# A change to a kernel

A Trainium2 kernel in raw Bass for eight cores. Each change is traced through the code before it is run; then its result is given, and at the end why.

## The inputs

From the reference program:

~~~python
kernel_name = 'mk_seq_postln_d1_jaxref_2048_bb01e1'
def setup_inputs(seed: int = 0):
    np.random.seed(seed)
    _w = jnp.asarray
    def _L0_attn_setup():
        import jax, jax.numpy as jnp
        import numpy as np
        D_MODEL = 2048
        N_HEADS = 16
        HEAD_DIM = D_MODEL // N_HEADS
        WINDOW = 256
        G = 16
        LN_EPS = 1e-05
        def _sparse_mask(T, dtype=jnp.float32):
            i = jnp.arange(T)[:, None]
            j = jnp.arange(T)[None, :]
            band = (j <= i) & (j >= i - WINDOW + 1)
            neg = jnp.array(-jnp.inf, dtype)
            mask = jnp.full((G + T, G + T), neg, dtype)
            mask = mask.at[:G, :].set(0.0)
            mask = mask.at[:, :G].set(0.0)
            mask = mask.at[G:, G:].set(jnp.where(band, jnp.array(0.0, dtype), neg))
            return mask
        key = jax.random.key(seed)
        ks = jax.random.split(key, 6)
        B, T, D = (2, 2048, D_MODEL)
        s = 1.0 / np.sqrt(D)
        return {'x': jax.random.normal(ks[0], (B, T, D), jnp.float32), 'global_tokens': jax.random.normal(ks[1], (1, G, D), jnp.float32) * 0.02, 'ln_scale': jnp.ones((D,), jnp.float32), 'ln_bias': jnp.zeros((D,), jnp.float32), 'Wq': jax.random.normal(ks[2], (D, D), jnp.float32) * s, 'Wk': jax.random.normal(ks[3], (D, D), jnp.float32) * s, 'Wv': jax.random.normal(ks[4], (D, D), jnp.float32) * s, 'Wo': jax.random.normal(ks[5], (D, D), jnp.float32) * s}
    _L0_attn_in = _L0_attn_setup()
    def _L0_ffn_setup():
        import jax, jax.numpy as jnp
        import numpy as np
        DIM = 2048
        HID = 5632
        ZERO_POINT = 128.0
        def _qlinear(x, wq, scale):
            W = (wq.astype(jnp.float32) - ZERO_POINT) * scale[:, None]
            return jnp.einsum('bsd,hd->bsh', x, W)
        key = jax.random.key(seed)
        ks = jax.random.split(key, 7)
        B, S = (4, 2048)
        sg = jax.random.uniform(ks[1], (HID,)) * (0.02 / np.sqrt(DIM)) + 0.0001
        su = jax.random.uniform(ks[3], (HID,)) * (0.02 / np.sqrt(DIM)) + 0.0001
        sd = jax.random.uniform(ks[5], (DIM,)) * (0.02 / np.sqrt(HID)) + 0.0001
        return {'x': jax.random.normal(ks[0], (B, S, DIM), dtype=jnp.float32), 'wq_gate': jax.random.randint(ks[2], (HID, DIM), 0, 256, dtype=jnp.int32), 's_gate': sg, 'wq_up': jax.random.randint(ks[4], (HID, DIM), 0, 256, dtype=jnp.int32), 's_up': su, 'wq_down': jax.random.randint(ks[6], (DIM, HID), 0, 256, dtype=jnp.int32), 's_down': sd}
    _L0_ffn_in = _L0_ffn_setup()
    _d = {
        "L0_attn_x": _L0_attn_in["x"],
        "L0_attn_global_tokens": _L0_attn_in["global_tokens"],
        "L0_attn_ln_scale": _L0_attn_in["ln_scale"],
        "L0_attn_ln_bias": _L0_attn_in["ln_bias"],
        "L0_attn_Wq": _L0_attn_in["Wq"],
        "L0_attn_Wk": _L0_attn_in["Wk"],
        "L0_attn_Wv": _L0_attn_in["Wv"],
        "L0_attn_Wo": _L0_attn_in["Wo"],
        "L0_ffn_wq_gate": _L0_ffn_in["wq_gate"],
        "L0_ffn_s_gate": _L0_ffn_in["s_gate"],
        "L0_ffn_wq_up": _L0_ffn_in["wq_up"],
        "L0_ffn_s_up": _L0_ffn_in["s_up"],
        "L0_ffn_wq_down": _L0_ffn_in["wq_down"],
        "L0_ffn_s_down": _L0_ffn_in["s_down"],
    }
    _x0 = _d["L0_attn_x"]
    _d["L0_attn_x"] = jax.random.normal(jax.random.fold_in(jax.random.key(seed), 1), (8, 2048, 2048), dtype=_x0.dtype)
    del _x0
    return _d
~~~

## The kernel

This version passes the check below. Parts that the changes do not touch are left out, as marked.

~~~python
import numpy as np
import ml_dtypes
import concourse.bass as bass
import concourse.mybir as mybir
from concourse.bass_utils import run_bass_kernel_spmd
F32 = mybir.dt.float32
BF16 = mybir.dt.bfloat16
I32 = mybir.dt.int32
AX = mybir.AxisListType
AF = mybir.ActivationFunctionType
ALU = mybir.AluOpType
bfdt = ml_dtypes.bfloat16
D = 2048
T = 2048
NH = 16
HD = 128
G = 16
HID = 5632
NHB = HID // 128
NCK = NHB // 4
WIN = 256
NT = T // 128
NB = T // 512
ND = D // 128
EPS = 1e-5
QSCALE = float(HD) ** -0.5
NEG = -1.0e30
KB = 1024
SW = 400
class Sem:
    def __init__(self, nc, name):
        self.g = nc.semaphore(name)
        self.h = self.g.__enter__()
        self.n = 0
    @property
    def tok(self):
        return (self, self.n)
class Queues:
    def __init__(self, done):
        self.done = done
# ... lines 41 to 49 left out
    def op(self, who, fn, *toks, inc=True):
        need = self._need(who, toks)
        sem = self.done[who] if inc else None
        if sem is not None:
            sem.n += 1
        self.q[who].append((need, fn, sem, 1))
        return (sem, sem.n) if sem is not None else None
    def dma(self, who, sem, out, in_, *toks):
        need = self._need(who, toks)
        sem.n += 16
        self.q[who].append((need, lambda e: e.dma_start(out=out, in_=in_), sem, 16))
        return (sem, sem.n)
    def wait(self, who, *toks):
        self.q[who].append((self._need(who, toks), None, None, 0))
    def emit(self, blk):
        for who, put in (("pe", blk.tensor), ("dve", blk.vector), ("act", blk.scalar),
                         ("sp", blk.sync), ("pool", blk.gpsimd)):
            def body(e, items=self.q[who]):
                for need, fn, sem, k in items:
                    for s, n in need:
                        e.wait_ge(s.h, n)
                    if fn is not None:
                        ins = fn(e)
                        if sem is not None:
                            ins.then_inc(sem.h, k)
            put(body)
def build_nc():
    nc = bass.Bass("TRN2", target_bir_lowering=False)
    x_in = nc.dram_tensor("x", [T, D], F32, kind="ExternalInput").ap()
    g_in = nc.dram_tensor("g", [128, ND * G], F32, kind="ExternalInput").ap()
    lnw_in = nc.dram_tensor("lnw", [128, ND], F32, kind="ExternalInput").ap()
    lnb_in = nc.dram_tensor("lnb", [128, ND], F32, kind="ExternalInput").ap()
    wq_in = nc.dram_tensor("wq", [NH, 128, D], F32, kind="ExternalInput").ap()
    wk_in = nc.dram_tensor("wk", [NH, 128, D], F32, kind="ExternalInput").ap()
    wv_in = nc.dram_tensor("wv", [NH // 2, 128, ND * 256], F32, kind="ExternalInput").ap()
    wo_in = nc.dram_tensor("wo", [4, 128, ND * 512], F32, kind="ExternalInput").ap()
    wg_in = nc.dram_tensor("wg", [NHB, 128, D], I32, kind="ExternalInput").ap()
    wu_in = nc.dram_tensor("wu", [NHB, 128, D], I32, kind="ExternalInput").ap()
    wd_in = nc.dram_tensor("wd", [4, NCK, 128, 2048], I32, kind="ExternalInput").ap()
    sg_in = nc.dram_tensor("sgv", [128, NHB], F32, kind="ExternalInput").ap()
    su_in = nc.dram_tensor("suv", [128, NHB], F32, kind="ExternalInput").ap()
    sd_in = nc.dram_tensor("sdv", [128, D], F32, kind="ExternalInput").ap()
    id_in = nc.dram_tensor("ident", [128, 128], BF16, kind="ExternalInput").ap()
    mk_in = nc.dram_tensor("mask", [128, 256], F32, kind="ExternalInput").ap()
    out_dram = nc.dram_tensor("out", [T, D], F32, kind="ExternalOutput").ap()
    r2_dram = nc.dram_tensor("r2sp", [T, D], F32, kind="Internal").ap()
    ao_dram = nc.dram_tensor("aosp", [NH, 128, T], BF16, kind="Internal").ap()
    v2_dram = nc.dram_tensor("v2sp", [4, 8, 128, 512], F32, kind="Internal").ap()
    def sems(name, n):
        return [Sem(nc, "%s%d" % (name, i)) for i in range(n)]
    s_c = sems("s_c", 4)
    s_g = Sem(nc, "s_g")
    s_sd = Sem(nc, "s_sd")
    s_x = sems("s_x", 4)
    s_wqk = sems("s_wqk", 4)
    s_wv = Sem(nc, "s_wv")
    s_ao = sems("s_ao", 2)
    s_wos = sems("s_wos", 4)
    s_aob = sems("s_aob", 3)
    s_xr = sems("s_xr", 2)
# ... lines 110 to 122 stand in the diff
    def sba(name, cols, dt):
        return outer.enter_context(nc.sbuf_tensor(name, [128, cols], dt))
    ident = sba("identt", 128, BF16)
    lnw = sba("lnwt", ND, F32)
    lnb = sba("lnbt", ND, F32)
    sgt = sba("sgtt", NHB, F32)
    sut = sba("sutt", NHB, F32)
    epsv = sba("epsvt", 1, F32)
    smt = sba("smt", 8 * 32, F32)
    pb = [outer.enter_context(nc.psum_tensor("pb%d" % i, [128, 512], F32)) for i in range(8)]
    base = (nc.sbuf_base + 63) // 64 * 64
    def at(name, cols, dt, off):
        return nc.alloc_sbuf_tensor_at(name, [128, cols], dt, offset=base + off)
    X2, HM, GU, WD, TP, SD = 0, 64 * KB, 152 * KB, 176 * KB, 192 * KB, 196 * KB
    xnfm = at("xnfmt", ND * T, BF16, X2)
    xt = [at("xt%d" % i, D, F32, HM + 8 * KB * i) for i in range(4)]
    n1 = [at("n1t%d" % i, D, BF16, HM + 32 * KB + 4 * KB * i) for i in range(8)]
    wqk = [at("wqkt%d" % i, D, BF16, HM + 64 * KB + 4 * KB * i) for i in range(4)]
    wvt = at("wvt", ND * 256, BF16, WD + 8 * KB)
    qb = [at("qbt%d" % i, T, BF16, GU + (16 - 16 * i) * KB) for i in range(2)]
    kb = [at("kbt%d" % i, T, BF16, GU + (20 - 16 * i) * KB) for i in range(2)]
    vb = [at("vbt%d" % i, NT * 256, BF16, (WD, GU + 8 * KB)[i]) for i in range(2)]
    A0 = HM + 80 * KB
    sm = [at("smx%d" % i, SW, F32, A0 + 1600 * i) for i in range(3)]
    pt = [at("ptt%d" % i, 512, BF16, A0 + 4800 + 1024 * i) for i in range(3)]
    A1 = TP
    pn = [at("pnt%d" % i, 512, BF16, A1 + 1024 * i) for i in range(3)]
    aostg = [at("aostg%d" % i, 512, BF16, A1 + 3072 + 1024 * i) for i in range(2)]
    vg = [at("vgt%d" % i, 256, BF16, A1 + 5120 + 512 * i) for i in range(2)]
    kg = [at("kgt%d" % i, G, BF16, A1 + 6144 + 64 * i) for i in range(2)]
    rsum = [at("rsumt%d" % i, 4, F32, A1 + 6272 + 32 * i) for i in range(3)]
    mask = at("maskt", 256, F32, A1 + 6400)
    g_fm = at("g_fmt", ND * G, BF16, A1 + 7424)
    xn2 = [at("xn2t%d" % p, ND * 1024, BF16, X2 + 32 * KB * p) for p in range(2)]
    hmid = at("hmidt", NHB * 1024, BF16, HM)
    woT = at("woTt", 4 * ND * 512, BF16, HM)
# ... lines 159 to 171 stand in the diff
    def stat_slot(i):
        o = i * 32
        return dict(st=smt[:, o:o + 24], ag=smt[:, o + 24:o + 26], mean=smt[:, o + 24:o + 25],
                    var=smt[:, o + 25:o + 26], sq=smt[:, o + 26:o + 27],
                    rstd=smt[:, o + 27:o + 28], blk=lambda k: smt[:, o + 6 * k:o + 6 * k + 6])
    def rstd_of(sl, *toks):
        t1 = op("dve", lambda e: e.bn_aggr(sl["ag"], sl["st"]), *toks)
        t2 = op("act", lambda e: e.activation(sl["sq"], sl["var"], AF.Sqrt,
                                              bias=epsv[:, 0:1]), t1)
        return op("dve", lambda e: e.reciprocal(sl["rstd"], sl["sq"]), t2)
    def rstd_exp_ln(sl, *toks):
        t1 = op("dve", lambda e: e.bn_aggr(sl["ag"], sl["st"]), *toks)
        t2 = op("act", lambda e: e.activation(sl["sq"], sl["var"], AF.Ln, bias=epsv[:, 0:1]), t1,
                t_eps)
        return op("act", lambda e: e.activation(sl["rstd"], sl["sq"], AF.Exp, scale=-0.5), t2)
    t_id = dma("act", s_c[0], ident[:, :], id_in[:, :])
    dma("act", s_c[1], lnw[:, :], lnw_in[:, :])
    t_ln = dma("act", s_c[1], lnb[:, :], lnb_in[:, :])
    t_mask = dma("act", s_c[2], mask[:, :], mk_in[:, :])
# ... lines 191 to 193 left out
    t_x1 = {}
    t_n1 = {}
    t_n1free = {}
    t_wqk = {}
    t_wqkfree = {}
    t_wv = {}
    t_wvfree = {}
    def load_x1(tt):
        t_x1[tt] = dma("sp", s_x[tt % 4], xt[tt % 4][:, :], x_in[tt * 128:(tt + 1) * 128, :],
                       t_n1.get(tt - 4))
    def wslot(h, q):
        return 2 * (h % 2) + q
    def load_wqk(h, *toks):
        for q, src in ((0, wk_in), (1, wq_in)):
            s = wslot(h, q)
            t_wqk[(h, q)] = dma("pool", s_wqk[s], wqk[s][:, :], src[h],
                                t_wqkfree.get((h - 2, q)), *toks)
    def load_wv(j):
        t_wv[j] = dma("pool", s_wv, wvt[:, :], wv_in[j], t_wvfree.get(j - 1))
# ... lines 213 to 251 stand in the diff
                else:
# ... lines 253 to 274 stand in the diff
    t_v = {}
    t_vg = {}
    t_s = {}
    t_pv = {}
    npj = [0]
    def pj_bank():
        npj[0] += 1
        return (0, 1)[npj[0] % 2]
    def proj_kq(h, q, b):
        w = wqk[wslot(h, q)]
        bank = pj_bank()
        dst = (kb, qb)[q][h % 2]
        for dc in range(ND):
            t1 = op("pe", lambda e, dc=dc: e.matmul(
                pb[bank][:, :], w[:, dc * 128:(dc + 1) * 128],
                xnfm[:, dc * T + b * 512:dc * T + (b + 1) * 512],
                start=(dc == 0), stop=(dc == ND - 1)),
                t_wqk[(h, q)], *t_xn[b].values(), bfree.get(bank), inc=(dc == ND - 1))
            if dc < ND - 1:
                yield 2
        t_wqkfree[(h, q)] = t1
        bfree[bank] = t_kq[(h, q, b)] = op("act", lambda e: e.activation(
            dst[:, b * 512:(b + 1) * 512], pb[bank][:, :], AF.Copy,
            scale=QSCALE if q else 1.0), t1, t_s.get((h - 2, NT - 1)))
        yield 2
    def proj_kg(h):
        w = wqk[wslot(h, 0)]
        bank = pj_bank()
        def f(e):
            for dc in range(ND):
                ins = e.matmul(pb[bank][:, 0:G], w[:, dc * 128:(dc + 1) * 128],
                               g_fm[:, dc * G:(dc + 1) * G], start=(dc == 0), stop=(dc == ND - 1))
            return ins
        t1 = op("pe", f, t_wqk[(h, 0)], t_g, bfree.get(bank))
        bfree[bank] = t_kg[h] = op("act", lambda e: e.copy(kg[h % 2][:, :], pb[bank][:, 0:G]),
                                   t1, t_s.get((h - 2, NT - 1)))
        yield 2
    def proj_v(j, tt, who):
        bank = pj_bank()
        dst = vb[j % 2]
# ... lines 315 to 321 left out
        t_wvfree[j] = t1
        out = dst[:, tt * 256:(tt + 1) * 256]
        if who == "act":
            t2 = op("act", lambda e: e.copy(out, pb[bank][:, 0:256]), t1,
                    t_pv.get((2 * j - 3, NT - 1)))
        else:
            t2 = op("dve", lambda e: e.tensor_copy(out, pb[bank][:, 0:256]), t1,
                    t_pv.get((2 * j - 3, NT - 1)))
        bfree[bank] = t_v[(j, tt)] = t2
        yield 1
    def proj_vg(j):
        bank = pj_bank()
        def f(e):
            for dc in range(ND):
                ins = e.matmul(pb[bank][0:G, 0:256], g_fm[:, dc * G:(dc + 1) * G],
                               wvt[:, dc * 256:(dc + 1) * 256], start=(dc == 0), stop=(dc == ND - 1))
            return ins
        t1 = op("pe", f, t_wv[j], t_g, bfree.get(bank))
        t_wvfree[j] = t1
        bfree[bank] = t_vg[j] = op("dve", lambda e: e.tensor_copy(vg[j % 2][0:G, :], pb[bank][0:G, 0:256]),
                                   t1, t_zero, t_pv.get((2 * j - 3, NT - 1)))
        yield 16
# ... lines 344 to 347 left out
    t_ao = {}
# ... lines 349 to 353 left out
        lo, par, bank = lo_of(t), h % 2, 2 + u % 2
        def f(e):
            e.matmul(pb[bank][:, lo:384], qb[par][:, t * 128:(t + 1) * 128],
                     kb[par][:, (t - 2) * 128 + lo:(t + 1) * 128], start=True, stop=True)
            return e.matmul(pb[bank][:, 384:SW], qb[par][:, t * 128:(t + 1) * 128], kg[par][:, :],
                            start=True, stop=True)
        t1 = op("pe", f, t_kq[(h, 0, t // 4)], t_kq[(h, 1, t // 4)], t_kg[h], bfree.get(bank))
        t_s[(h, t)] = t1
# ... lines 362 to 368 left out
        t2 = op("dve", lambda e: e.tensor_tensor(edge, edge, mk, ALU.add), t1, t_mask)
        t3 = op("dve", lambda e: e.tensor_reduce(r[:, 0:1], pb[bank][:, lo:SW], AX.X, ALU.max,
                                                 negate=True), t2, t_exp.get(u - 3))
        bfree[bank] = t_exp[u] = op("act", lambda e: e.activation(
            s[:, lo:SW], pb[bank][:, lo:SW], AF.Exp, bias=r[:, 0:1], scale=1.0,
            accum_out=r[:, 1:2]), t3, t_p.get(u - 3))
# ... lines 375 to 378 left out
        t1 = op("dve", lambda e: e.reciprocal(r[:, 2:3], r[:, 1:2]), t_exp[u])
# ... lines 380 to 384 left out
        def f(e):
            for j in range(lo // 128, 4):
                ins = e.transpose(trb[k][:, j * 128:(j + 1) * 128],
                                  pn[u % 3][:, j * 128:(j + 1) * 128], ident[:, :])
            return ins
        t_t[u] = op("pe", f, t_p[u], bfree.get(k))
        bfree[k] = t_pt[u] = op("act", lambda e: e.copy(pt[u % 3][:, lo:512], trb[k][:, lo:512]),
                     t_t[u], t_pv.get(units[u - 3]) if u >= 3 else None)
# ... lines 393 to 396 left out
        def f(e):
            for c in range(lo // 128, 4):
                if c < 3:
                    kt = t - 2 + c
                    w = vb[j % 2][:, kt * 256 + o:kt * 256 + o + 128]
                else:
                    w = vg[j % 2][:, o:o + 128]
                ins = e.matmul(pb[k][:, (t % 4) * 128:(t % 4 + 1) * 128], w,
                               pt[u % 3][:, c * 128:(c + 1) * 128], start=(c == lo // 128), stop=(c == 3))
            return ins
        t_pv[(h, t)] = op("pe", f, t_pt[u], t_v[(j, t)], t_vg[j], bfree.get(k))
# ... lines 408 to 413 left out
    def draw(stream, weight):
        while weight > 0:
            w = next(stream, None)
            if w is None:
                return
            weight -= w
    def step(unit, stream, weight):
        u = None
        if unit is not None:
            units.append(unit)
            u = len(units) - 1
            u_scores(u)
            nstep[0] = u
        else:
            nstep[0] += 1
        n = nstep[0]
        if 0 <= n - 1 < len(units):
            u_norm(n - 1)
        draw(stream, weight / 3)
        if 0 <= n - 2 < len(units):
            u_trans(n - 2)
        draw(stream, weight / 3)
        if 0 <= n - 3 < len(units):
            u_pv(n - 3)
        draw(stream, weight / 3)
    nstep = [0]
    def chain(*gens):
        for g in gens:
            for w in g:
                yield w
    def weave(main, side, every):
        have = 0
        for w in main:
            have += w
            yield w
            if have >= every:
                have -= every
                x = next(side, None)
                if x is not None:
                    yield x
        for x in side:
            yield x
    def kq(h, b):
        return chain(proj_kq(h, 0, b), proj_kq(h, 1, b))
# ... lines 458 to 485 stand in the diff
        step((0, t), st, 24)
    draw(st, BIG)
    t_xt_done = t_n1[NT - 1]
    t_n1_done = t_n1free[NT - 1]
    t_wo = [None] * 4
    def load_wo(i):
        sl, ch = i // 4, i % 4
        c0 = ch * ND * 128
# ... lines 494 to 502 stand in the diff
        for b in range(NB):
            v = []
            if h == 2:
                v = [vt(1, range(4 * b, 4 * b + 4), "dve")]
            elif h % 2 == 0:
                v = [vt(j, range(8 + 2 * b, 10 + 2 * b), "dve")]
            elif j + 1 < NH // 2:
                v = [vt(j + 1, range(2 * b, 2 * b + 2), "dve")]
            head = [proj_kg(h)] if b == 0 else []
            if b == 0:
                gens = head + [kq(h, b)] + v
            else:
                gens = head + v + [kq(h, b)]
            if h == 2 and b == 0:
                gens.append(proj_vg(1))
            if h % 2 == 1 and j + 1 < NH // 2 and b == NB - 1:
                gens.append(proj_vg(j + 1))
            weight = 64 + (64 if h == 2 else 32 if v else 0)
# ... lines 521 to 528 stand in the diff
        if h % 2 == 0 and j + 1 < NH // 2:
            load_wv(j + 1)
# ... lines 531 to 572 stand in the diff
        v1 = v1t[tt % 2]
        for e4 in range(4):
            bank = e4 % (2 if tt == 0 else 4)
            for hc in range(NH):
                t1 = op("pe", lambda e, e4=e4, bank=bank, hc=hc: e.matmul(
                    pb[bank][:, :],
                    aob[b % 3][:, hc * 256 + half * 128:hc * 256 + half * 128 + 128],
                    woT[:, (e4 * ND + hc) * 512:(e4 * ND + hc + 1) * 512],
                    start=(hc == 0), stop=(hc == NH - 1)),
                    t_aob[b], t_wo[e4], bfree.get(bank), inc=(hc == NH - 1))
                yield 2
            part = v1[:, e4 * 512:(e4 + 1) * 512]
            t2 = op("dve", lambda e, part=part, bank=bank: e.scalar_tensor_tensor(
# ... lines 586 to 593 stand in the diff
                load_aob(b + 3)
        t4 = rstd_of(sl, t3)
# ... lines 596 to 641 stand in the diff
        for tc in range(2):
            banks = []
            for gu in range(2):
                bank = ngrp[0] % 6
                ngrp[0] += 1
                def f(e, gu=gu, bank=bank, tc=tc):
                    for dc in range(ND):
                        ins = e.matmul(pb[bank][:, :], w[gu][:, dc * 128:(dc + 1) * 128],
                                       xn2[p][:, dc * 1024 + tc * 512:dc * 1024 + tc * 512 + 512],
                                       start=(dc == 0), stop=(dc == ND - 1))
                    return ins
                t1 = op("pe", f, t_guw[(p, hb)], t_xn2[8 * p + 3], t_xn2[8 * p + 7],
                        bfree.get(bank))
                banks.append((bank, t1))
            s = nsil[0] % 2
            nsil[0] += 1
            (bg, tg), (bu, tu) = banks
            bfree[bg] = op("act", lambda e, bg=bg, s=s: e.activation(
                silt[s][:, :], pb[bg][:, :], AF.Silu, scale=sgt[:, hb:hb + 1]),
                tg, sil_free.get(s), t_sgu)
            hsl = hmid[:, hb * 1024 + tc * 512:hb * 1024 + (tc + 1) * 512]
            bfree[bu] = sil_free[s] = op("dve", lambda e, bu=bu, s=s, hsl=hsl: e.scalar_tensor_tensor(
                hsl, pb[bu][:, :], sut[:, hb:hb + 1], silt[s][:, :], ALU.mult, ALU.mult),
                tu, bfree[bg], t_sgu, t_wo_done if p == 0 else t_dn[(0, 4 * NCK - 1)])
        t_gu[(p, hb)] = t1
        t_h[p] = bfree[bu]
        if hb + 3 < NHB:
            load_gu(p, hb + 3, t1)
        if (p, hb + 2) in t_gul and (p, hb + 2) not in t_guw:
            center_gu(p, hb + 2)
    def gate_up(p, hook):
        for hb in range(NHB):
# ... lines 674 to 680 left out
    def load_wd(p, k, *toks):
        b = k % nwd(p)
        t_wdl[(p, k)] = dma("pool", s_wd[b], wdt[b][:, :], wd_in[k // NCK, k % NCK], *toks)
    def center_wd(p, k):
        t_wdw[(p, k)] = center(wdt[k % nwd(p)], t_wdl[(p, k)])
    def down_mm(p, k, ti, first, last, *toks):
        def f(e):
            for j in range(4):
                hb = (k % NCK) * 4 + j
                ins = e.matmul(pb[ti][:, :],
                               hmid[:, hb * 1024 + ti * 128:hb * 1024 + (ti + 1) * 128],
                               wdt[k % nwd(p)][:, j * 512:(j + 1) * 512],
                               start=(first and j == 0), stop=(last and j == 3))
            return ins
        return op("pe", f, t_wdw[(p, k)], *toks)
    def after_chunk(p, k, t1, tail_hook):
        t_dn[(p, k)] = t1
        n = nwd(p)
        if k + n < 4 * NCK:
            load_wd(p, k + n, t1)
        tail_hook(k)
        if k + 2 < 4 * NCK:
            center_wd(p, k + 2)
    t_v2s = {}
    nv = [0]
    def down_a(hook):
        for k in range(4 * NCK):
            e4, ck = k // NCK, k % NCK
            for ti in range(8):
# ... lines 710 to 720 stand in the diff
    t_lnld = {}
    t_lnst = {}
    def ln3_load(ti):
        s = ti % 2
        last = [t_v2s[(e, j)] for e in range(3, 4) for j in range(8)] if ti < 2 else []
        a = dma("sp", s_v2l[s], v2at[s][:, :].rearrange("p (e k) -> p e k", e=4),
                v2_dram[:, ti].rearrange("e p k -> p e k"),
                t_v2s[(0, ti)], t_v2s[(1, ti)], t_v2s[(2, ti)], t_v2s[(3, ti)],
                t_lnst.get(ti - 2), *last)
        b = dma("sp", s_r2l[s], r2at[s][:, :], r2_dram[ti * 128:(ti + 1) * 128, :],
                t_r2[ti], t_lnst.get(ti - 2))
        t_lnld[ti] = (a, b)
    def ln3_tile(ti):
        s = ti % 2
        sl = stat_slot(s)
        v = v2at[s]
        t1 = op("dve", lambda e: e.tensor_tensor(v[:, :], v[:, :], r2at[s][:, :], ALU.add),
                *t_lnld[ti])
        for e4 in range(4):
            t2 = op("dve", lambda e, e4=e4: e.bn_stats(sl["blk"](e4), v[:, e4 * 512:(e4 + 1) * 512]),
                    t1)
        t3 = rstd_of(sl, t2)
        t4 = op("dve", lambda e: e.tensor_scalar(v[:, :], v[:, :], sl["mean"], sl["rstd"],
                                                 ALU.subtract, ALU.mult), t3)
        t_lnst[ti] = dma("sp", s_out[s], out_dram[ti * 128:(ti + 1) * 128, :], v[:, :], t4)
    def down_b():
        t_res = {}
        for ti in range(8):
            t_res[ti] = dma("sp", s_r2b[ti], v2bt[ti][:, :],
# ... lines 750 to 773 stand in the diff
            for ti in range(8):
                t1 = down_mm(1, k, ti, ck == 0, ck == NCK - 1, t_h[1],
                             bfree.get(ti) if ck == 0 else None)
# ... lines 777 to 798 stand in the diff
            center_wd(0, 0)
            center_wd(0, 1)
    gate_up(0, hook_a)
    def hook_d(k):
        if k == 4 * NCK - 10:
            for hb in range(3):
                load_gu(1, hb, t_gu[(0, NHB - 1)])
        if k == 4 * NCK - 3:
            center_gu(1, 0)
            center_gu(1, 1)
    down_a(hook_d)
    ln3_load(0)
    ln3_load(1)
    def hook_b(hb):
        if hb >= 3 and hb % 5 == 3 and hb // 5 < 8:
            ti = hb // 5
# ... lines 815 to 817 left out
        if hb == NHB - 1:
# ... lines 819 to 821 left out
    for k in range(4, 10):
        load_wd(1, k, t_gu[(1, NHB - 1)])
# ... lines 824 to 826 left out
    Q.wait("sp", *[s.tok for s in s_out])
# ... lines 828 to 831 left out
def host_prepare(L0_attn_x, L0_attn_global_tokens, L0_attn_ln_scale, L0_attn_ln_bias,
# ... lines 833 to 839 left out
    lnw = ac(np.asarray(L0_attn_ln_scale, np.float32).reshape(ND, 128).T)
    lnb = ac(np.asarray(L0_attn_ln_bias, np.float32).reshape(ND, 128).T)
# ... lines 842 to 858 left out
    ident = np.eye(128, dtype=bfdt)
# ... lines 860 to 867 left out
    for core in range(8):
# ... lines 869 to 881 left out
~~~

## The check

Each version is built for the chip and then run in the instruction-level simulator with its race detector on. The run must end, and the outputs must be finite and agree with the reference within bounds. A version can fail by a data race, a semaphore race, a deadlock, NaN or inf, wrong values, a read of memory that it has not written, or a refusal by the build. The simulator fills memory that was never written with NaN and refuses most reads of bytes that still belong to an earlier tile.

## Change 1, to the kernel above

~~~diff
--- before.py
+++ after.py
@@ -110,13 +110,13 @@
     s_r2s = sems("s_r2s", 2)
     s_gu = sems("s_gu", 3)
     s_wd = sems("s_wd", 10)
-    s_v2s = sems("s_v2s", 3)
+    s_v2s = sems("s_v2s", 8)
     s_v2l = sems("s_v2l", 2)
     s_r2l = sems("s_r2l", 2)
     s_r2b = sems("s_r2b", 8)
     s_out = sems("s_out", 2)
     Q = Queues({"pe": Sem(nc, "s_pe"), "dve": Sem(nc, "s_dve"), "act": Sem(nc, "s_act"),
-                "sp": None, "pool": None})
+                "sp": None, "pool": Sem(nc, "s_pool")})
     op, dma = Q.op, Q.dma
     from contextlib import ExitStack
     outer = ExitStack()
@@ -159,13 +159,13 @@
     aob = [at("aobt%d" % i, NH * 256, BF16, HM + 64 * KB + 8 * KB * i) for i in range(3)]
     gut = [(at("wgt%d" % i, D, BF16, GU + 8 * KB * i),
             at("wut%d" % i, D, BF16, GU + 8 * KB * i + 4 * KB)) for i in range(3)]
-    n2t = [at("n2t%d" % i, D, BF16, GU + 16 * KB + 4 * KB * i) for i in range(2)]
+    n2t = [at("n2t%d" % i, D, BF16, SD + 4 * KB * i) for i in range(2)]
     wdt = [at("wdt%d" % i, D, BF16, WD + 4 * KB * i) for i in range(4)]
     wdt += [at("wdx%d" % i, D, BF16, GU + 4 * KB * i) for i in range(6)]
     v1t = [at("v1t%d" % i, D, F32, WD + 8 * KB * i) for i in range(2)]
     silt = [at("silt%d" % i, 512, F32, TP + 2 * KB * i) for i in range(2)]
     sd_bc = at("sd_bct", D, F32, SD)
-    v2st = [at("v2st%d" % i, 512, F32, X2 + 2 * KB * i) for i in range(3)]
+    v2st = [at("v2st%d" % i, 512, F32, X2 + 2 * KB * i) for i in range(8)]
     v2at = [at("v2at%d" % i, D, F32, X2 + 8 * KB * i) for i in range(2)]
     r2at = [at("r2at%d" % i, D, F32, X2 + 16 * KB + 8 * KB * i) for i in range(2)]
     v2bt = [at("v2bt%d" % i, D, F32, X2 + 8 * KB * i) for i in range(8)]
@@ -213,39 +213,47 @@
     for tt in range(4):
         load_x1(tt)
     t_g = dma("pool", s_g, g_fm[:, :], g_in[:, :])
-    load_wqk(0, t_x1[1])
+    load_wqk(0, t_x1[2])
     load_wv(0)
     bfree = {}
-    def ln1_tile(tt):
-        x = xt[tt % 4]
+    t_rstd1 = {}
+    def ln1_stats(tt):
         sl = stat_slot(tt % 4)
         for e4 in range(4):
-            t1 = op("dve", lambda e, e4=e4: e.bn_stats(sl["blk"](e4), x[:, e4 * 512:(e4 + 1) * 512]),
-                    t_x1[tt])
-        t2 = rstd_exp_ln(sl, t1)
+            t1 = op("dve", lambda e, e4=e4: e.bn_stats(
+                sl["blk"](e4), xt[tt % 4][:, e4 * 512:(e4 + 1) * 512]), t_x1[tt])
+        t_rstd1[tt] = rstd_exp_ln(sl, t1)
+    def ln1_norm(tt):
+        sl = stat_slot(tt % 4)
         t_n1[tt] = op("dve", lambda e: e.tensor_scalar(
-            n1[tt % 8][:, :], x[:, :], sl["mean"], sl["rstd"], ALU.subtract, ALU.mult),
-            t2, t_n1free.get(tt - 8))
+            n1[tt % 8][:, :], xt[tt % 4][:, :], sl["mean"], sl["rstd"], ALU.subtract, ALU.mult),
+            t_rstd1[tt], t_n1free.get(tt - 8))
         if tt + 4 < NT:
             load_x1(tt + 4)
     t_xn = {}
-    trb = {k: pb[k][:, :].bitcast(BF16) for k in (4, 6, 7)}
-    def transpose_tile1(tt):
-        for g in range(4):
-            k = 6 + g % 2
+    trb = {k: pb[k][:, :].bitcast(BF16) for k in (2, 3, 4, 5, 6, 7)}
+    def transposed(tiles, banks):
+        n = len(tiles)
+        per = 4 // n
+        w = n * 128
+        for g in range(ND // per):
+            k, who = banks[g % len(banks)]
             def f(e, g=g, k=k):
-                for i in range(4):
-                    c = 4 * g + i
-                    ins = e.transpose(trb[k][:, i * 128:(i + 1) * 128],
-                                      n1[tt % 8][:, c * 128:(c + 1) * 128], ident[:, :])
+                for m in range(per):
+                    for i, tt in enumerate(tiles):
+                        c = g * per + m
+                        o = (m * n + i) * 128
+                        ins = e.transpose(trb[k][:, o:o + 128],
+                                          n1[tt % 8][:, c * 128:(c + 1) * 128], ident[:, :])
                 return ins
-            t1 = op("pe", f, t_id, t_n1[tt], bfree.get(k))
-            t_n1free[tt] = t1
-            for i in range(4):
-                c = 4 * g + i
-                dst = xnfm[:, c * T + tt * 128:c * T + (tt + 1) * 128]
-                src = trb[k][:, i * 128:(i + 1) * 128]
-                if k == 6:
+            t1 = op("pe", f, t_id, *[t_n1[tt] for tt in tiles], bfree.get(k))
+            for tt in tiles:
+                t_n1free[tt] = t1
+            for m in range(per):
+                c = g * per + m
+                dst = xnfm[:, c * T + tiles[0] * 128:c * T + tiles[0] * 128 + w]
+                src = trb[k][:, m * w:(m + 1) * w]
+                if who == "act":
                     t2 = op("act", lambda e, c=c, dst=dst, src=src: e.activation(
                         dst, src, AF.Identity, scale=lnw[:, c:c + 1], bias=lnb[:, c:c + 1]),
                         t1, t_ln)
@@ -253,22 +261,7 @@
                     t2 = op("dve", lambda e, c=c, dst=dst, src=src: e.tensor_scalar(
                         dst, src, lnw[:, c:c + 1], lnb[:, c:c + 1], ALU.mult, ALU.add), t1, t_ln)
             bfree[k] = t2
-            t_xn.setdefault(tt // 4, {})[k] = t2
-    def transpose_block(b):
-        for c in range(ND):
-            k = 6 + c % 2
-            def f(e, c=c, k=k):
-                for i in range(4):
-                    ins = e.transpose(trb[k][:, i * 128:(i + 1) * 128],
-                                      n1[(4 * b + i) % 8][:, c * 128:(c + 1) * 128], ident[:, :])
-                return ins
-            t1 = op("pe", f, t_id, t_n1[4 * b + 3], bfree.get(k))
-            for i in range(4):
-                t_n1free[4 * b + i] = t1
-            bfree[k] = op("act", lambda e, c=c, k=k: e.activation(
-                xnfm[:, c * T + b * 512:c * T + (b + 1) * 512], trb[k][:, 0:512], AF.Identity,
-                scale=lnw[:, c:c + 1], bias=lnb[:, c:c + 1]), t1, t_ln)
-            t_xn.setdefault(b, {})[k] = bfree[k]
+            t_xn.setdefault(tiles[0] // 4, {})[who] = t2
             yield 4
     t_kq = {}
     t_kg = {}
@@ -458,28 +451,56 @@
     def vt(j, tiles, who):
         return chain(*[proj_v(j, tt, who) for tt in tiles])
     BIG = 1 << 30
+    AA = ((6, "act"), (7, "act"))
+    AD = ((6, "act"), (7, "dve"))
+    def run(*gens):
+        draw(chain(*gens), BIG)
+    def ln1_next():
+        tt = lnq[0]
+        lnq[0] += 1
+        if tt + 1 < NT:
+            ln1_stats(tt + 1)
+        ln1_norm(tt)
+    lnq = [0]
+    ln1_stats(0)
     for tt in range(4):
-        ln1_tile(tt)
-        transpose_tile1(tt)
-    load_wqk(1, t_x1[5])
-    for tt in range(4, 8):
-        ln1_tile(tt)
-    draw(chain(proj_kg(0), kq(0, 0), proj_vg(0), vt(0, range(4), "act"), transpose_block(1)), BIG)
-    for tt in range(8, 12):
-        ln1_tile(tt)
-    st = weave(chain(kq(0, 1), vt(0, range(4, 8), "act"), proj_kg(1), kq(1, 0), kq(1, 1)),
-               transpose_block(2), 12)
-    draw(st, 64)
-    for t in range(8):
+        ln1_next()
+        run(transposed([tt], AA))
+    load_wqk(1, t_x1[6])
+    ln1_next()
+    run(proj_kg(0), kq(0, 0))
+    ln1_next()
+    run(proj_vg(0), vt(0, range(0, 2), "act"), transposed([4, 5], AD))
+    ln1_next()
+    run(vt(0, range(2, 4), "act"))
+    ln1_next()
+    run(transposed([6, 7], AD))
+    ln1_next()
+    run(kq(0, 1))
+    ln1_next()
+    st = weave(vt(0, range(4, 8), "act"), transposed([8, 9], AD), 8)
+    run(st)
+    ln1_next()
+    run(proj_kg(1), kq(1, 0))
+    ln1_next()
+    st = weave(kq(1, 1), transposed([10, 11], AD), 8)
+    for t in range(0, 4):
         step((0, t), st, 16)
-    draw(st, BIG)
-    for tt in range(12, 16):
-        ln1_tile(tt)
-    st = weave(chain(kq(0, 2), vt(0, range(8, 12), "act"), kq(1, 2)), transpose_block(3), 9)
-    draw(st, 96)
+    run(st)
+    ln1_next()
+    st = chain(kq(0, 2), vt(0, range(8, 12), "act"))
+    for t in range(4, 6):
+        step((0, t), st, 16)
+    ln1_next()
+    for t in range(6, 8):
+        step((0, t), st, 16)
+    run(weave(st, transposed([12, 13], AD), 8))
+    ln1_next()
+    ln1_next()
+    st = weave(kq(1, 2), transposed([14, 15], AD), 8)
     for t in range(8, 12):
-        step((0, t), st, 26)
-    draw(st, BIG)
+        step((0, t), st, 16)
+    run(st)
     st = chain(kq(0, 3), vt(0, range(12, 16), "act"), kq(1, 3))
     draw(st, 96)
     for t in range(12, 16):
@@ -494,9 +515,24 @@
         t_wo[sl] = dma("pool", s_wos[sl],
                        woT[:, sl * ND * 512 + c0:sl * ND * 512 + c0 + ND * 128],
                        wo_in[sl][:, c0:c0 + ND * 128], t_xt_done, t_n1_done)
+    load_wqk(2)
     load_wv(1)
-    load_wqk(2)
     load_wqk(3)
+    t_aob = {}
+    t_aofree = {}
+    t_x = {}
+    t_r2 = {}
+    def load_aob(b):
+        t_aob[b] = dma("sp", s_aob[b % 3],
+                       aob[b % 3][:, :].rearrange("p (h k) -> p h k", h=NH),
+                       ao_dram[:, :, b * 256:(b + 1) * 256].rearrange("h p k -> p h k"),
+                       t_aofree.get(b - 3), t_ao[4 * (NH - 1) + b // 2],
+                       (t_proj_done if b else t_wqkfree[(NH - 2, 1)]),
+                       *(t_attn if b == 2 else ()))
+    def load_x(tt):
+        t_x[tt] = dma("sp", s_xr[tt % 2], v1t[tt % 2][:, :],
+                      x_in[tt * 128:(tt + 1) * 128, :], t_r2.get(tt - 2),
+                      t_wvfree[NH // 2 - 1], t_pv[(NH - 3, NT - 1)])
     order = iter([(h, t) for h in range(1, NH) for t in range(NT)])
     for h in range(2, NH):
         j = h // 2
@@ -521,8 +557,13 @@
             st = chain(*gens)
             i = (h - 2) * NB + b
             n = 5 if i % 4 == 1 and i < 48 else 4
+            draw(st, 12)
             for _ in range(n):
-                step(next(order), st, weight / n)
+                step(next(order), st, (weight - 12) / n)
+            if h == NH - 1 and b == 2:
+                load_aob(0)
+                load_x(0)
+                load_x(1)
             draw(st, BIG)
             if i % 3 == 2 and i // 3 < 16:
                 load_wo(i // 3)
@@ -531,42 +572,42 @@
         if h + 2 < NH:
             load_wqk(h + 2)
     t_proj_done = (Q.done["pe"], Q.done["pe"].n)
-    t_aob = {}
-    t_aofree = {}
-    t_x = {}
-    t_r2 = {}
+    t_sd = [None]
+    t_gul = {}
+    t_guw = {}
+    t_gu = {}
+    t_h = {}
+    sil_free = {}
+    nsil = [0]
+    def load_gu(p, hb, *toks):
+        s = hb % 3
+        dma("pool", s_gu[s], gut[s][0][:, :], wg_in[hb], t_attn[0], *toks)
+        t_gul[(p, hb)] = dma("pool", s_gu[s], gut[s][1][:, :], wu_in[hb])
+    def center(tile, *toks):
+        return op("dve", lambda e: e.tensor_scalar(tile[:, :], tile[:, :], -128.0, None,
+                                                   ALU.add), *toks)
+    def center_gu(p, hb):
+        center(gut[hb % 3][0], t_gul[(p, hb)])
+        t_guw[(p, hb)] = center(gut[hb % 3][1])
     t_n2 = {}
     t_n2free = {}
     t_xn2 = {}
-    def load_aob(b):
-        t_aob[b] = dma("sp", s_aob[b % 3],
-                       aob[b % 3][:, :].rearrange("p (h k) -> p h k", h=NH),
-                       ao_dram[:, :, b * 256:(b + 1) * 256].rearrange("h p k -> p h k"),
-                       t_aofree.get(b - 3), t_ao[4 * (NH - 1) + b // 2],
-                       t_proj_done if b else t_wqkfree[(NH - 2, 1)],
-                       *(t_attn if b == 2 else ()))
-    def load_x(tt):
-        t_x[tt] = dma("sp", s_xr[tt % 2], v1t[tt % 2][:, :],
-                      x_in[tt * 128:(tt + 1) * 128, :], t_r2.get(tt - 2),
-                      t_wvfree[NH // 2 - 1], t_pv[(NH - 3, NT - 1)])
     trv = [trb[6], trb[7]]
-    def transpose_tile(tt):
+    def transpose_quarter(tt, b):
         p, tl = tt // 8, tt % 8
-        for b in range(4):
-            bank = 6 + b % 2
-            def f(e, b=b, bank=bank):
-                for k in range(4):
-                    c = 4 * b + k
-                    ins = e.transpose(trv[bank - 6][:, k * 128:(k + 1) * 128],
-                                      n2t[tt % 2][:, c * 128:(c + 1) * 128], ident[:, :])
-                return ins
-            t1 = op("pe", f, t_n2[tt], bfree.get(bank))
-            t_n2free[tt] = t1
-            dst = xn2[p][:, :].rearrange("p (c k) -> p c k", c=ND)
-            bfree[bank] = t_xn2[tt] = op(
-                "act", lambda e, b=b, bank=bank: e.copy(
-                    dst[:, 4 * b:4 * b + 4, tl * 128:(tl + 1) * 128],
-                    trv[bank - 6][:, 0:512].rearrange("p (c k) -> p c k", c=4)), t1)
+        bank = 6 + b % 2
+        def f(e):
+            for k in range(4):
+                c = 4 * b + k
+                ins = e.transpose(trv[bank - 6][:, k * 128:(k + 1) * 128],
+                                  n2t[tt % 2][:, c * 128:(c + 1) * 128], ident[:, :])
+            return ins
+        t1 = op("pe", f, t_n2[tt], bfree.get(bank))
+        t_n2free[tt] = t1
+        dst = xn2[p][:, :].rearrange("p (c k) -> p c k", c=ND)
+        bfree[bank] = t_xn2[tt] = op("act", lambda e: e.copy(
+            dst[:, 4 * b:4 * b + 4, tl * 128:(tl + 1) * 128],
+            trv[bank - 6][:, 0:512].rearrange("p (c k) -> p c k", c=4)), t1)
     def wo_tile(tt):
         b, half = tt // 2, tt % 2
         sl = stat_slot(tt % 2)
@@ -586,8 +627,9 @@
                 part, part, 2.0, pb[bank][:, :], ALU.mult, ALU.add), t1, t_x[tt])
             bfree[bank] = t2
             t3 = op("dve", lambda e, part=part, e4=e4: e.bn_stats(sl["blk"](e4), part), t2)
-            if e4 == 2 and tt > 0:
-                transpose_tile(tt - 1)
+            if e4 in (1, 2) and tt > 0:
+                transpose_quarter(tt - 1, 2 * e4 - 2)
+                transpose_quarter(tt - 1, 2 * e4 - 1)
         if half == 1:
             t_aofree[b] = t1
             if b + 3 < 8:
@@ -596,46 +638,30 @@
         n2 = n2t[tt % 2]
         t_n2[tt] = op("dve", lambda e: e.tensor_scalar(
             n2[:, :], v1[:, :], sl["mean"], sl["rstd"], ALU.subtract, ALU.mult),
-            t4, t_n2free.get(tt - 2), t_s[(NH - 2, NT - 1)])
+            t4, t_n2free.get(tt - 2), *t_attn)
         t5 = op("dve", lambda e: e.tensor_scalar(
             v1[:, :], v1[:, :], sl["mean"], sl["rstd"], ALU.subtract, ALU.mult), t_n2[tt])
         t_r2[tt] = dma("sp", s_r2s[tt % 2], r2_dram[tt * 128:(tt + 1) * 128, :], v1[:, :], t5)
         if tt + 2 < NT:
             load_x(tt + 2)
-    load_x(0)
-    load_x(1)
-    load_aob(0)
+    load_aob(1)
     st = wo_tile(0)
     for u in order:
         step(u, st, 18)
     for _ in range(3):
         step(None, st, 18)
     t_attn = [(Q.done[w], Q.done[w].n) for w in ("pe", "dve", "act")]
-    load_aob(1)
     load_aob(2)
-    t_sd = dma("sp", s_sd, sd_bc[:, :], sd_in[:, :], *t_attn)
     draw(st, BIG)
+    for hb in range(3):
+        load_gu(0, hb)
     for tt in range(1, NT):
         draw(wo_tile(tt), BIG)
+        if 9 <= tt < 12:
+            center_gu(0, tt - 9)
     t_wo_done = (Q.done["pe"], Q.done["pe"].n)
     dma("sp", s_c[3], sgt[:, :], sg_in[:, :])
     t_sgu = dma("sp", s_c[3], sut[:, :], su_in[:, :])
-    t_gul = {}
-    t_guw = {}
-    t_gu = {}
-    t_h = {}
-    sil_free = {}
-    nsil = [0]
-    def load_gu(p, hb, *toks):
-        s = hb % 3
-        dma("pool", s_gu[s], gut[s][0][:, :], wg_in[hb], t_attn[0], *toks)
-        t_gul[(p, hb)] = dma("pool", s_gu[s], gut[s][1][:, :], wu_in[hb])
-    def center(tile, *toks):
-        return op("dve", lambda e: e.tensor_scalar(tile[:, :], tile[:, :], -128.0, None,
-                                                   ALU.add), *toks)
-    def center_gu(p, hb):
-        center(gut[hb % 3][0], t_gul[(p, hb)])
-        t_guw[(p, hb)] = center(gut[hb % 3][1])
     ngrp = [0]
     def gate_up_block(p, hb):
         w = gut[hb % 3]
@@ -710,11 +736,11 @@
                 t1 = down_mm(0, k, ti, ck == 0, ck == NCK - 1, t_h[0],
                              bfree.get(ti) if ck == 0 else None)
                 if ck == NCK - 1:
-                    s = nv[0] % 3
+                    s = nv[0] % 8
                     nv[0] += 1
                     bfree[ti] = op("dve", lambda e, s=s, ti=ti, e4=e4: e.tensor_tensor(
                         v2st[s][:, :], pb[ti][:, :], sd_bc[:, e4 * 512:(e4 + 1) * 512], ALU.mult),
-                        t1, t_sd, t_gu[(0, NHB - 1)], s_v2s[s].tok)
+                        t1, t_sd[0], t_gu[(0, NHB - 1)], s_v2s[s].tok)
                     t_v2s[(e4, ti)] = dma("sp", s_v2s[s], v2_dram[e4, ti], v2st[s][:, :],
                                           bfree[ti])
             after_chunk(0, k, t1, hook)
@@ -750,24 +776,32 @@
                             r2_dram[(8 + ti) * 128:(9 + ti) * 128, :],
                             t_r2[8 + ti], t_gu[(1, NHB - 1)], t_lnst[6], t_lnst[7])
         t_st = {}
+        t_add = {}
         def evac(e4, ti, t1):
             s = ti % 2
             vs = v2bt[ti][:, e4 * 512:(e4 + 1) * 512]
-            sl = stat_slot(ti)
             bfree[ti] = op("dve", lambda e: e.tensor_tensor(
                 silt[s][:, :], pb[ti][:, :], sd_bc[:, e4 * 512:(e4 + 1) * 512], ALU.mult),
                 t1, sil_free.get(s))
-            t2 = op("dve", lambda e: e.tensor_tensor(vs, vs, silt[s][:, :], ALU.add),
-                    bfree[ti], t_res[ti])
-            sil_free[s] = t2
-            t_st[ti] = op("dve", lambda e: e.bn_stats(sl["blk"](e4), vs), t2)
+            who = "pool" if e4 < 3 else "dve"
+            t_add[ti] = sil_free[s] = op(who, lambda e: e.tensor_tensor(vs, vs, silt[s][:, :], ALU.add),
+                                         bfree[ti], t_res[ti])
+        def stats(e4, ti):
+            sl = stat_slot(ti)
+            t_st[ti] = op("dve", lambda e: e.bn_stats(
+                sl["blk"](e4), v2bt[ti][:, e4 * 512:(e4 + 1) * 512]), t_add[ti])
         def finish_tile(ti):
             sl = stat_slot(ti)
             v = v2bt[ti]
             t3 = rstd_of(sl, t_st[ti])
-            t4 = op("dve", lambda e: e.tensor_scalar(v[:, :], v[:, :], sl["mean"], sl["rstd"],
-                                                     ALU.subtract, ALU.mult), t3)
-            dma("sp", s_out[ti % 2], out_dram[(8 + ti) * 128:(9 + ti) * 128, :], v[:, :], t4)
+            n = 4 if ti == 7 else 1
+            w = D // n
+            for q in range(n):
+                part = v[:, q * w:(q + 1) * w]
+                t4 = op("dve", lambda e, part=part: e.tensor_scalar(
+                    part, part, sl["mean"], sl["rstd"], ALU.subtract, ALU.mult), t3)
+                dma(("sp", "act")[q % 2], s_out[(ti + q) % 2],
+                    out_dram[(8 + ti) * 128:(9 + ti) * 128, q * w:(q + 1) * w], part, t4)
         none = lambda k: None
         for k in range(3 * NCK + 1):
             e4, ck = k // NCK, k % NCK
@@ -777,22 +811,24 @@
                 if ck == NCK - 1:
                     evac(e4, ti, t1)
             after_chunk(1, k, t1, none)
+            if ck == 1 and e4 > 0:
+                for ti in range(8):
+                    stats(e4 - 1, ti)
+        for ti in range(8):
+            stats(2, ti)
         for k in range(3 * NCK + 3, 4 * NCK):
             center_wd(1, k)
         for ti in range(8):
             for k in range(3 * NCK + 1, 4 * NCK):
                 t1 = down_mm(1, k, ti, False, k == 4 * NCK - 1)
             evac(3, ti, t1)
+            stats(3, ti)
             finish_tile(ti)
-    load_gu(0, 0)
-    load_gu(0, 1)
-    center_gu(0, 0)
-    center_gu(0, 1)
     def hook_a(hb):
         if hb == 1:
-            transpose_tile(NT - 1)
-            load_gu(0, 2, t_n2free[NT - 1], t_n2free[NT - 2])
-            center_gu(0, 2)
+            for b in range(4):
+                transpose_quarter(NT - 1, b)
+            t_sd[0] = dma("sp", s_sd, sd_bc[:, :], sd_in[:, :], t_n2free[NT - 1], t_n2free[NT - 2])
         if hb == NHB - 1:
             for k in range(4):
                 load_wd(0, k, t_r2[NT - 1], t_r2[NT - 2])
~~~

### Trace

1. The hunks, in order.
   - `s_v2s` and `v2st` grow from 3 to 8. A `pool` completion semaphore is added.
   - `n2t` moves from `GU + 16*KB` to `SD`.
   - LN1 is split into `ln1_stats` and `ln1_norm`. `transposed` replaces two transposers on banks 6 and 7. `t_xn` is keyed by engine.
   - The head-0 schedule is rewritten. `load_wqk(2)` precedes `load_wv(1)`.
   - `load_aob(0)` and `load_x(0/1)` are issued at h=15, b=2, and `load_aob(1)` before the last units.
   - `transpose_quarter` replaces `transpose_tile`. `t_n2` waits on `*t_attn`.
   - `load_gu(0, 0..2)` comes after attention and `center_gu` at tt 9..11. The `sd_bc` load moves to `hook_a`.
   - `down_b` puts adds on Pool, delays the statistics, and splits the last store over SP and ACT.

2. LN1 order. `ln1_next` runs 16 times: 0..3 in the loop, 4 before `kq(0,0)`, 5 after it, 6, 7, then 8 to 15. `transposed([4,5])` is traced after norm 5, `[6,7]` after 7, `[8,9]` after 9, `[10,11]` after 11, `[12,13]` after 13 and `[14,15]` after 15. Norm 8 needs `t_n1free[0]`, norm 13 needs `t_n1free[5]`, and norm 15 needs `t_n1free[7]`; all exist. `load_wqk(1, t_x1[6])` needs `load_x1(6)`, which norm 2 issues. Stats of tt+1 use slot (tt+1)%4, last read by norm tt-3, which they follow through `t_x1[tt+1]` (its load waits on `t_n1[tt-3]`), and the ACT write of `rstd` follows a later `bn_aggr`. This closes.

3. Does `t_xn[b]` cover both evacuating engines? With `AD` and two tiles, per=2, so g runs 0..7: even groups go to bank 6 (act), odd to bank 7 (dve). `[who]` keeps the latest token of each, and counts on one engine are monotone. With `AA` only the last act token is needed. Column span: `c*T + tiles[0]*128`, width 256, from `m*w` in the bank, which matches `o = (m*n + i)*128`. This closes.

4. Head-0 units. Scores (0,0..3) follow `kq(0,0)`; (0,4) follows `run(st)`, and `kq(0,1)` was drawn earlier. (0,8) follows the run that drains `kq(0,2)` and v tiles 8..11. Tokens exist when read.

5. Early loads at h=15, b=2 (i=54). Units consumed are 55*4+12 = 232, so the last is (15,7) and `u_pv` has reached (15,4). `t_ao[60]` is needed at (15,3) and exists. `aob[0]` is HM+64..72 KiB, the `wqk` slots 0 and 1 of head 14; `t_wqkfree[(14,1)]` covers them on the PE. `v1t[0]` is WD+0..8 KiB, the old `vb[0]`, covered by `t_pv[(13,15)]`; `v1t[1]` is `wvt`, covered by `t_wvfree[7]`. `load_aob(1)` waits on `t_proj_done`, assigned just before. This closes.

6. Is `*t_attn` defined when `wo_tile(0)` reaches `t_n2`? 236 units go in the loop and 240 exist, so 4 remain. Seven steps of weight 18 draw 3*3 yields each, 63 in all. `wo_tile(0)` has 4*16 = 64 yields before the statistics tail. It pauses at yield 63, and the tail is reached only by `draw(st, BIG)`, after the assignment. It is narrow, but it closes.

7. What else lives at `SD`? TP = 192 KiB and SD = 196 KiB, so SD = A1 + 4096 bytes. The attention buffers run past that: `aostg[i]` at `A1 + 3072 + 1024*i` gives `aostg[1]` = A1+4096..5120, exactly SD+0..1024. `vg` is A1+5120..6144, `kg` and `rsum` follow, `mask` is A1+6400..7424, `g_fm` A1+7424..7936. The new `n2t[0]` is SD+0..4096 = A1+4096..8192 and covers all of them. `n2t[1]` is A1+8192..12288 and is clear.

8. Which accesses to those bytes does the first `n2t[0]` write wait for? It waits on `t4, t_n2free.get(tt - 2), *t_attn`. `t_attn` holds counts of `Q.done` for pe, dve and act. That covers `vg`, `kg`, `rsum`, `mask` and `g_fm`, all read by compute engines. `aostg[1]` is different: its reader is the DMA that stores it to `ao_dram`, whose completion goes to an `s_ao` semaphore, not to a `Q.done` count. A compute count covers only the copy into `aostg`.

9. Is that store ordered by another route? `load_aob(b)` waits on `t_ao[4*(NH-1) + b//2]`. Tile 0 depends on `t_aob[0]`, hence `t_ao[60]`. `t_ao[61]` is waited by `load_aob(2)`, `t_ao[62]` by `load_aob(4)` after tile 3, and `t_ao[63]` by `load_aob(6)` after tile 7. The last four stores are 60..63 over two staging buffers. With alternation, `aostg[1]` is last read by store 63; were the parity reversed, by store 62. Neither is waited before tile 0's `t_n2[0]`. The staging lines (408 to 413) are left out, so the exact slot index is unseen; a two-buffer reuse wait there could only cover stores up to 61. `t_x[0]` is older still.

10. Can the old layout explain itself? There `sd_bc` was loaded over the same bytes by an SP DMA after `*t_attn`, and `n2t` was in GU, covered by PE reads alone. If the store was also issued from SP, its read and that write were two DMAs of one queue; the Trainium skill's DMA page says that within one engine's queue, a later descriptor's completion implies the earlier one has finished reading. The new writer is the VectorE, outside any DMA queue, so that argument is gone. The same page says that the ordering an author has is the completion semaphore, and DVE waits on no `s_ao` value for the last store. After the last PV copy, DVE has one remaining matmul's tail, a few statistics ops and then the write, while the store has a fixed cost near 2 µs. So nothing orders the DMA read of `aostg[1]` with the `tensor_scalar` write of `n2t[0]`. This is a data race.

11. GU loads. `load_gu(0, 0..2)` waits on `t_attn[0]`; GU holds `qb`, `kb` and `vb[1]`, all last read by the PE. `n2t` has left GU. The new `sd_bc` load waits on `t_n2free[15]` and `[14]`, the last reads of both `n2t`. This closes.

12. `v2st` is X2+0..16 KiB, under the dead `xn2[0]`, guarded by `t_gu[(0, NHB-1)]`. s equals ti, with one semaphore per slot. `ln3_load` waits for all eight stores of e4=3. This closes.

13. `down_b`. The Pool add touches SBUF only. DVE rewrites `silt[s]` after `sil_free[s]`, the Pool token. `stats(e4-1)` runs before `t_add` is replaced and waits on it. Pool load waits are on earlier PE work, so no cycle appears. For tile 7, q=0,2 go to `s_out[1]` from SP and q=1,3 to `s_out[0]` from ACT; the only later wait is for both totals. This closes.

14. One fault stands: `n2t[0]` at SD is overwritten by DVE with an `aostg[1]` store possibly in flight. It lies in the event order, on every schedule. The residual doubt is the unseen staging lines. A data race is forecast.

Verdict before the run: it fails with a data race (chance of passing: 12 in 100).

### Result

The version failed with a data race.

~~~text
RaceCondition: Single-core race (core 0)
WRITE(n2t0_100) without proper synchronization with prior op READ(aostg1_77) that updates s_ao1 to 512, but this WRITE only waited on s_ao1 >= 496. The prior op is SDMA packets on HWDGE queue of SP (qSPDynamicHW) engines 0,1,2,3,4,5,6,7,8,9,10,11,12,13,14,15 (#83 on engine 0).
Prior Instruction I-25338 :  SP DMACopy out=[dt.bfloat16@aosp_set+3933696:[[2048, 128], [1, 512]]] in=[dt.bfloat16@aostg1_77_set:[[512, 128], [1, 512]]] queue=qSPDynamicHW mode=Copy oob_is_err=True cce_op=AluOpType.bypass single_packet=False ant_dge_precooked=True  update:S[s_ao1]+=16
Current Instruction I-21147 : DVE TensorScalarPtr out=[dt.bfloat16@n2t0_100_set:[[2048, 128], [1, 2048]]] in=[dt.float32@v1t0_112_set:[[2048, 128], [1, 2048]], dt.float32@smt_set+24:[[256, 128], [1, 1]], dt.float32@smt_set+27:[[256, 128], [1, 1]]] op0=AluOpType.subtract reverse0=False op1=AluOpType.mult reverse1=False apply_transpose=False is_tensor_scalar_addr=False is_scalar_tensor_tensor=False is_tensor_tensor_scan=False negate_second_output=False  update:S[s_dve]++1
~~~

## Trying a fix

Steps 7 to 10 found it: DVE writes `n2t[0]` while SP's store still reads `aostg[1]`. 64 stores over two semaphores make `s_ao1` 512 store 63; DVE had only 496, store 61. The `t_n2` write needs `t_ao[4 * NH - 1]`; its completed read frees the moved buffer.

~~~diff
--- before.py
+++ after.py
@@ -639,5 +639,5 @@
         t_n2[tt] = op("dve", lambda e: e.tensor_scalar(
             n2[:, :], v1[:, :], sl["mean"], sl["rstd"], ALU.subtract, ALU.mult),
-            t4, t_n2free.get(tt - 2), *t_attn)
+            t4, t_n2free.get(tt - 2), t_ao[4 * NH - 1], *t_attn)
         t5 = op("dve", lambda e: e.tensor_scalar(
             v1[:, :], v1[:, :], sl["mean"], sl["rstd"], ALU.subtract, ALU.mult), t_n2[tt])
~~~

The write now waits for `s_ao1` to reach 512, so the last read of `aostg[1]` is complete. The tail of `wo_tile(0)` is traced after the last unit, so key 63 should exist. SP queues that store before anything that needs `t_n2[0]`, so no cycle appears. `aostg[0]` ends below `SD`. The remaining risk is a second fault behind this one, in the early loads or `down_b`; none was found in the printed lines. Chance of passing: 88 in 100.

The patched version passed the check.

The run confirms that waiting for store 63 clears the reported race and that no second fault shows in the simulator; the patched version was not run on a chip. The patch cures the fault. It gives up no hunk of the change, only the chance for the first `n2t[0]` write to overlap the final store. For later tiles the same wait adds nothing, since DVE runs in order.

## Why change 1 failed

The deciding rule is the Trainium skill's DMA page: only the full completion count shows a DMA done. Here a compute count covers the copy into the staging buffer, not the last store that reads it.

In the passing kernel `n2t` was in GU. The writer of these bytes was the `sd_bc` load, issued on SP after the stores; within one ring a later packet's write comes after an earlier packet's read, which is likely what satisfied the checker. A chip has the same unordered pair and could store overwritten attention output; whether the DVE chain usually arrives later is not run.

The trace in hindsight. The forecast of a data race was right, and the patched version passes with the missing wait alone. Step 8 decided it: a compute count "covers only the copy into `aostg`". Step 9 added that a reuse wait reaches only store 61, which the credited count confirms.

Step 9 left the slot index open, since the staging lines are left out; the message settles it as `aostg[1]` for the last store. Step 10 assumed that the store is on SP, which the message confirms. Its DMA argument holds only for packets of one ring, where a later write comes after an earlier read; a DMA's packets may be spread over engines, and nothing is ordered across those. Its estimate of how close the write follows the store is a guess that the runs do not settle.

To carry over. When a buffer moves onto bytes that a DMA store last read, check that the first new writer is ordered after that store's read: for example by a wait, its own or one that it follows, for the full count of the store's completion semaphore, or, where the writer is itself a DMA, by packet order within one ring. Counts of the compute engines cover only the filling of the staging buffer, unless their engine had waited for the store, directly or through another wait.
